# A change to a kernel

A Trainium2 kernel in raw Bass for eight cores. Each change is traced through the code before it is run; then its result is given, and at the end why.

## The inputs

The reference program's inputs, by name, type and shape, before any split over the cores:

~~~text
L0_attn_x: float32 [4, 1024, 256]
L0_attn_g_norm: float32 [256]
L0_attn_Wq: float32 [256, 2048]
L0_attn_Wkv: float32 [256, 256]
L0_attn_Wout: float32 [2048, 256]
L0_attn_g_out: float32 [256]
L0_ffn_w_gate: int8 [256, 1024]
L0_ffn_w_up: int8 [256, 1024]
L0_ffn_w_down: int8 [1024, 256]
L0_ffn_s_gate: float32 [1024]
L0_ffn_s_up: float32 [1024]
L0_ffn_s_down: float32 [256]
~~~

## The kernel

This version passes the check below. Parts that the changes do not touch are left out, as marked.

~~~python
import concourse.bass as bass
from concourse import mybir
from contextlib import ExitStack
CORES = 8
def bass_mqa_postln_swiglu_core(nc, x, g_norm, w_q, w_kv, w_out, g_out,
                                w_gate, w_up, w_down, s_gate, s_up, s_down, out):
    F32, F32R, I8 = mybir.dt.float32, mybir.dt.float32r, mybir.dt.int8
    ALU, ACT, AX = mybir.AluOpType, mybir.ActivationFunctionType, mybir.AxisListType
    w_gate, w_up, w_down = (w.bitcast(I8) for w in (w_gate, w_up, w_down))
    P = 128
    T, D = x.shape
    OWN = out.shape[0]
    DH = w_kv.shape[1] // 2
    H = w_q.shape[1] // DH
    INTER = w_gate.shape[1]
    assert DH == P and D == 2 * P and T == 2 * OWN
    C = D // P
    NT, HT = T // P, OWN // P
    W = 2 * OWN
    UH = NT // 2
    PAIRS = H // 2
    STEPS = 2 * UH
    UNITS = PAIRS * STEPS
    NB = 4
    AHEAD = 2
    KO = INTER // P
    NF = 4
    LAG = 4
    LN_EPS, L2_EPS, SCALE = 1e-5, 1e-12, 16.0
    Q_EPS = L2_EPS / (SCALE * SCALE)
    PASSES = ((0, 1), (1, 0), (0, 0))
    WHOLE = H - 2
    ITEMS = WHOLE + 4
    LAST = UNITS - STEPS
    HQ = OWN // 2
    PT = HT // 2
    HALVES = 2
    AT_Q, AT_DEN_ODD, AT_Y_ODD, AT_QT, AT_DEN_EVEN, AT_Y_EVEN = 0, 1, 2, 4, 5, 6
    x_v = x.rearrange("(g t p) d -> g p t d", p=P, t=PT)
    wq_v = w_q.rearrange("(c p) (k n) -> k p c n", p=P, k=PAIRS)
    wo_v = w_out.rearrange("(k h p) d -> k p h d", p=P, h=2)
    out_v = out.rearrange("(t p) d -> p t d", p=P)
    with ExitStack() as top:
        def sem(name):
            return top.enter_context(nc.semaphore(name))
        def sb(name, shape, dt, where=None):
            return (where or top).enter_context(nc.sbuf_tensor(name, shape, dt))
        ps_s = [top.enter_context(nc.psum_tensor(f"ps_s{i}", [P, W], F32)) for i in range(2)]
        ps_aux = top.enter_context(nc.psum_tensor("ps_aux", [P, W], F32))
        ps_out = top.enter_context(nc.psum_tensor("ps_out", [P, W], F32))
        ident = sb("ident", [P, P], F32)
        ones = sb("ones", [P, 2], F32)
        half_neg = sb("half_neg", [P, NT], F32)
        ln_eps, k_eps, q_eps = (sb(f"{n}_eps", [P, NT], F32) for n in ("ln", "k", "q"))
        silu_out = sb("silu_out", [P, 1], F32)
        stats = sb("stats", [P, NT, 6], F32)
        mv = sb("mv", [P, NT, 2], F32)
        var_eps = sb("var_eps", [P, NT], F32)
        rstd = sb("rstd", [P, NT], F32)
        sumsq = sb("sumsq", [P, NT], F32)
        sumsq_eps = sb("sumsq_eps", [P, NT], F32)
        rnorm = sb("rnorm", [P, NT], F32)
        k_sumsq = sb("k_sumsq", [P, NT], F32)
        k_sumsq_eps = sb("k_sumsq_eps", [P, NT], F32)
        k_rnorms = sb("k_rnorms", [P, NT], F32)
        g_col = sb("g_col", [P, C], F32)
        g_out_b = sb("g_out_b", [P, D], F32)
        wkv = [sb(f"wkv_{s}", [P, C, 2 * DH], F32R) for s in ("hi", "lo")]
        wq_raw = [sb(f"wq_raw{i}", [P, C, 2 * DH], F32) for i in range(2)]
        wq = [[sb(f"wq{i}_{s}", [P, C, 2 * DH], F32R) for s in ("hi", "lo")] for i in range(2)]
        wo_raw = [sb(f"wo_raw{i}", [P, 2, D], F32) for i in range(2)]
        wo = [[sb(f"wo{i}_{s}", [P, 2, D], F32R) for s in ("hi", "lo")] for i in range(2)]
        x_own = sb("x_own", [P, HT, D], F32)
        xnT = [sb(f"xnT_{s}", [P, C, T], F32R) for s in ("hi", "lo")]
        kT = [sb(f"kT_{s}", [P, T], F32R) for s in ("hi", "lo")]
        v = [sb(f"v_{s}", [P, NT, DH], F32R) for s in ("hi", "lo")]
        qT = [[sb(f"qT{i}_{s}", [P, 2, OWN], F32R) for s in ("hi", "lo")] for i in range(2)]
        sum_a, sum_b = sb("sum_a", [P, W], F32), sb("sum_b", [P, W], F32)
        fold_b = sb("fold_b", [P, OWN], F32)
        p_sum = [sb(f"p_sum{i}", [P, OWN], F32) for i in range(2)]
        rden = sb("rden", [P, 2, HT], F32)
        oT = [[sb(f"oT{i}_{s}", [P, OWN], F32R) for s in ("hi", "lo")] for i in range(2)]
        acc_y = sb("acc_y", [P, HT, D], F32)
        wi8 = [sb(f"wi8_{s}", [P, C, INTER], I8) for s in ("gate", "up")]
        wd8 = sb("wd8", [P, KO, D], I8)
# ... lines 86 to 88 left out
        with ExitStack() as early:
            x_other = sb("x_other", [P, HT, D], F32, early)
            xhat = sb("xhat", [P, NT, D], F32, early)
            k32 = sb("k32", [P, NT, DH], F32, early)
            k_sq = sb("k_sq", [P, NT, DH], F32, early)
            warm = sb("warm", [P, OWN], F32R, early)
            wkv_raw = sb("wkv_raw", [P, C, 2 * DH], F32, early)
        wg = [sb(f"w_{s}", [P, C, INTER], F32R) for s in ("gate", "up")]
        wd = sb("w_down", [P, KO, D], F32R)
        with ExitStack() as attn:
            p32 = [sb(f"p32_{i}", [P, W], F32, attn) for i in range(NB)]
            p_hi = [sb(f"p_hi{i}", [P, W], F32R, attn) for i in range(NB)]
            p_lo = [sb(f"p_lo{i}", [P, W], F32R, attn) for i in range(NB)]
            q32, q_sq = sb("q32", [P, W], F32, attn), sb("q_sq", [P, W], F32, attn)
        x2 = sb("x2", [P, HT, D], F32)
        x2T = [sb(f"x2T_{s}", [P, C, OWN], F32R) for s in ("hi", "lo")]
        silu = [sb(f"silu{i}", [P, HQ], F32) for i in range(NF)]
        h32 = [sb(f"h32_{i}", [P, HQ], F32) for i in range(NF)]
        h = [sb(f"h_{s}", [P, KO, OWN], F32R) for s in ("hi", "lo")]
        y = sb("y", [P, HT, D], F32)
        const_ready, warm_ready = sem("const_ready"), sem("warm_ready")
        x_loaded = [sem(f"x_loaded{g}") for g in range(NT // PT)]
        wkv_loaded, g_loaded, f_loaded, g_out_loaded = map(sem, ("wkv_loaded", "g_loaded", "f_loaded", "g_out_loaded"))
        wq_loaded = [sem(f"wq_loaded{i}") for i in range(2)]
        wo_loaded = [sem(f"wo_loaded{i}") for i in range(2)]
        wkv_hi, wkv_lo, wq_hi, wq_lo, wo_hi, wo_lo = map(sem, ("wkv_hi", "wkv_lo", "wq_hi", "wq_lo", "wo_hi", "wo_lo"))
        x_stats, x_mv, x_eps, x_rstd, x_hat = map(sem, ("x_stats", "x_mv", "x_eps", "x_rstd", "x_hat"))
        xt_mm, xt_hi, xt_lo = map(sem, ("xt_mm", "xt_hi", "xt_lo"))
        kv_mm, k_squared, v_hi, v_lo, k_sum, k_eps_added, k_rnorm, k_normed = map(
            sem, ("kv_mm", "k_squared", "v_hi", "v_lo", "k_sum", "k_eps_added", "k_rnorm", "k_normed"))
        kt_mm, kt_hi, kt_lo = map(sem, ("kt_mm", "kt_hi", "kt_lo"))
        q_mm, q_squared, q_copied, q_sum, q_eps_added, q_rnorm, q_normed = map(
            sem, ("q_mm", "q_squared", "q_copied", "q_sum", "q_eps_added", "q_rnorm", "q_normed"))
        qt_mm, qt_hi, qt_lo = map(sem, ("qt_mm", "qt_hi", "qt_lo"))
        s_mm, p_hi_done, p_lo_done, pv_mm = map(sem, ("s_mm", "p_hi_done", "p_lo_done", "pv_mm"))
# ... lines 124 to 130 left out
        gu_mm, silu_done, h_done, h_hi, down_mm = map(sem, ("gu_mm", "silu_done", "h_done", "h_hi", "down_mm"))
        y_scaled, y_sum, y_mv, y_eps, y_rstd, y_done, y_stored = map(
            sem, ("y_scaled", "y_sum", "y_mv", "y_eps", "y_rstd", "y_done", "y_stored"))
        h_lo = [sem(f"h_lo{u}") for u in range(HALVES * KO)]
        y_stats = [sem(f"y_stats{t}") for t in range(HT)]
        CONSTS, F_DMAS, F_CASTS = 7, 6, 6
        AT_START, AT_X, AT_KEYS, AT_NORM, AT_TURN = 11, (2, 4), 2, 8, 2
        def item_of(n):
            if n < LAST:
                return n // UH, n % UH
            return WHOLE + (n - LAST) // 2, (n - LAST) % 2
        def columns(e):
            if e < WHOLE:
                return slice(0, OWN)
            g = (e - WHOLE) // 2
            return slice(g * HQ, (g + 1) * HQ)
        def tiles(e):
            return range(columns(e).start // P, columns(e).stop // P)
        def bank(e):
            c = columns(e)
            return slice((e % 2) * OWN + c.start, (e % 2) * OWN + c.stop)
        def units_done(e):
            return UH * (e + 1) if e < WHOLE else LAST + 2 * (e - WHOLE + 1)
        def den_ps(e):
            start = 0 if e < WHOLE else OWN
            return ps_aux[:, start:start + 2 * len(tiles(e))].rearrange("p (t n) -> p t n", n=2)
        def y_ps(e):
            return ps_aux if e < ITEMS - 1 else ps_out
        def half(i):
            return slice(i * HT, (i + 1) * HT)
        def keys(i):
            return slice(i * OWN, (i + 1) * OWN)
        def x_tiles(g):
            return (x_own, x_other)[g // 2][:, (g % 2) * PT:(g % 2 + 1) * PT, :]
        def x_cols(g):
            return slice(g * HQ, (g + 1) * HQ)
        def xt_ps(g):
            return (ps_s[0], ps_aux)[g // 2][:, (g % 2) * OWN:(g % 2 + 1) * OWN].rearrange("p (c t) -> p c t", c=C)
        def q_step(k, hd=1):
            return hd + 1 if k == 0 else k + 2
        def q_sums(of, k, hd):
            return of[:, :] if k else of[:, :].rearrange("p (t h) -> p h t", h=2)[:, hd]
        def q_units(of, k, hd):
            return (of[:, :].rearrange("p (n d) -> p n d", d=DH) if k else
                    of[:, :].rearrange("p (t h d) -> p h t d", h=2, d=DH)[:, hd])
        def down_out(t):
            return (ps_out, ps_aux)[t // PT][:, (t % PT) * OWN:(t % PT) * OWN + D]
        def x2t_ps(g):
            return (ps_s[1], ps_aux)[g][:, OWN:W].rearrange("p (c t) -> p c t", c=C)
        def gate_up_ps(u, m):
            start = (u % 2) * OWN + m * HQ
            return ps_s[(u // 2) % 2][:, start:start + HQ]
        def chunk(u):
            return divmod(u, KO)
        block = top.enter_context(nc.Block())
        @block.sync
        def _(sp):
            for g in range(2):
                sp.dma_start(x_tiles(g), x_v[g]).then_inc(x_loaded[g], 16)
            sp.dma_start(wq_raw[0][:, :, :], wq_v[0]).then_inc(wq_loaded[0], 16)
            sp.dma_start(wkv_raw[:, :, :], w_kv.rearrange("(c p) n -> p c n", p=P)).then_inc(wkv_loaded, 16)
            for g in range(2, NT // PT):
                sp.dma_start(x_tiles(g), x_v[g]).then_inc(x_loaded[g], 16)
            sp.dma_start(wq_raw[1][:, :, :], wq_v[1]).then_inc(wq_loaded[1], 16)
            for k in range(2):
                sp.dma_start(wo_raw[k][:, :, :], wo_v[k]).then_inc(wo_loaded[k], 16)
            sp.dma_start(wi8[0][:, :, :], w_gate.rearrange("(c p) n -> p c n", p=P)).then_inc(f_loaded, 16)
            sp.dma_start(wi8[1][:, :, :], w_up.rearrange("(c p) n -> p c n", p=P)).then_inc(f_loaded, 16)
            sp.dma_start(wd8[:, :, :], w_down.rearrange("(k p) n -> p k n", p=P)).then_inc(f_loaded, 16)
            sp.dma_start(sg_col[:, :], s_gate.rearrange("(k p) -> p k", p=P), allow_slow_non_contiguous=True).then_inc(f_loaded, 16)
            sp.dma_start(su_col[:, :], s_up.rearrange("(k p) -> p k", p=P), allow_slow_non_contiguous=True).then_inc(f_loaded, 16)
            sp.dma_start(sd_b[:, :], s_down.rearrange("(a d) -> a d", a=1).partition_broadcast(P)).then_inc(f_loaded, 16)
            sp.dma_start(g_out_b[:, :], g_out.rearrange("(a d) -> a d", a=1).partition_broadcast(P)).then_inc(g_out_loaded, 16)
            for k in range(2, PAIRS):
                sp.wait_ge(wq_lo, k - 1)
                sp.dma_start(wq_raw[k % 2][:, :, :], wq_v[k]).then_inc(wq_loaded[k % 2], 16)
                sp.wait_ge(wo_lo, k - 1)
                sp.dma_start(wo_raw[k % 2][:, :, :], wo_v[k]).then_inc(wo_loaded[k % 2], 16)
            for t in range(HT):
                sp.wait_ge(y_done, t + 1)
                sp.dma_start(out_v[:, t, :], y[:, t, :]).then_inc(y_stored, 16)
            sp.wait_ge(y_stored, 16 * HT)
        @block.gpsimd
        def _(pool):
            nc.gpsimd.memset(ident[:, :], 0.0).then_inc(const_ready, 1)
            nc.gpsimd.memset(ones[:, :], 1.0).then_inc(const_ready, 1)
            nc.gpsimd.memset(half_neg[:, :], -0.5).then_inc(const_ready, 1)
            for to, eps in ((ln_eps, LN_EPS), (k_eps, L2_EPS), (q_eps, Q_EPS)):
                nc.gpsimd.memset(to[:, :], eps).then_inc(const_ready, 1)
            pool.wait_ge(const_ready, CONSTS - 1)
            nc.gpsimd.affine_select(out=ident[:, :], in_=ident[:, :], compare_op=ALU.not_equal, fill=1.0,
                                    base=0, pattern=[[-1, P]], channel_multiplier=1).then_inc(const_ready, 1)
            def rsqrt(to, eps_to, of, eps, cols, ready, added, done, value):
                n = cols.stop - cols.start
                pool.wait_ge(ready, value)
                nc.gpsimd.tensor_tensor(eps_to[:, cols], of, eps[:, 0:n], ALU.add).then_inc(added, 1)
                pool.wait_ge(added, value)
                nc.gpsimd.tensor_tensor(to[:, cols], eps_to[:, cols], half_neg[:, 0:n], ALU.pow).then_inc(done, 1)
            def x_rstds(g):
                tiles_g = slice(g * PT, (g + 1) * PT)
                rsqrt(rstd, var_eps, mv[:, tiles_g, 1], ln_eps, tiles_g, x_mv, x_eps, x_rstd, g + 1)
            def k_rsqrt(i):
                rsqrt(k_rnorms, k_sumsq_eps, k_sumsq[:, half(i)], k_eps, half(i), k_sum, k_eps_added, k_rnorm, i + 1)
            def q_rsqrt(k, hd=1):
                pool.wait_ge(q_sum, q_step(k, hd))
                n = NT if k else HT
                nc.gpsimd.tensor_tensor(q_sums(sumsq_eps, k, hd), q_sums(sumsq, k, hd), q_eps[:, 0:n], ALU.add).then_inc(q_eps_added, 1)
                pool.wait_ge(q_eps_added, q_step(k, hd))
                nc.gpsimd.tensor_tensor(q_sums(rnorm, k, hd), q_sums(sumsq_eps, k, hd), half_neg[:, 0:n], ALU.pow).then_inc(q_rnorm, 1)
            def wq_split(k):
                pool.wait_ge(wq_hi, k + 1)
                nc.gpsimd.tensor_tensor(wq[k % 2][1][:, :, :], wq_raw[k % 2][:, :, :], wq[k % 2][0][:, :, :], ALU.subtract).then_inc(wq_lo, 1)
            for g in range(2):
                x_rstds(g)
            wq_split(0)
            pool.wait_ge(wkv_hi, 1)
            nc.gpsimd.tensor_tensor(wkv[1][:, :, :], wkv_raw[:, :, :], wkv[0][:, :, :], ALU.subtract).then_inc(wkv_lo, 1)
            for g in range(2, NT // PT):
                x_rstds(g)
            q_rsqrt(0, 0)
            k_rsqrt(0)
            q_rsqrt(0, 1)
            wq_split(1)
            k_rsqrt(1)
            for k in range(PAIRS - 1):
                q_rsqrt(k + 1)
            def row_rstds(g, i):
                cols = slice(g * PT, (g + 1) * PT)
                rsqrt(rstd, var_eps, mv[:, cols, 1], ln_eps, cols, post_mv, post_eps, post_rstd, 2 * g + i + 1)
            for g in range(HALVES):
                for i in range(2):
                    row_rstds(g, i)
            for t in range(HT):
                rsqrt(rstd, var_eps, mv[:, t:t + 1, 1], ln_eps, slice(t, t + 1), y_mv, y_eps, y_rstd, t + 1)
        @block.scalar
        def _(act):
            def wq_split(k):
                act.wait_ge(wq_loaded[k % 2], 16 * (k // 2 + 1))
                if k >= 2:
                    act.wait_ge(q_mm, k - 1)
                act.activation(wq[k % 2][0][:, :, :], wq_raw[k % 2][:, :, :], ACT.Copy).then_inc(wq_hi, 1)
            def wo_split(k):
                act.wait_ge(wo_loaded[k % 2], 16 * (k // 2 + 1))
                if k >= 2:
                    act.wait_ge(y_mm, 2 * (k - 1))
                act.activation(wo[k % 2][0][:, :, :], wo_raw[k % 2][:, :, :], ACT.Copy).then_inc(wo_hi, 1)
            def cast(i):
                if i < 4:
                    to, of = wg[i // 2][:, i % 2, :], wi8[i // 2][:, i % 2, :]
                else:
                    to, of = (w[:, (i - 4) * (KO // 2):(i - 3) * (KO // 2), :] for w in (wd, wd8))
                act.activation(to, of, ACT.Copy).then_inc(f_cast, 1)
            def x_evac(g):
                act.wait_ge(xt_mm, g + 1)
                for c in range(C):
                    ins = act.activation(xnT[0][:, c, x_cols(g)], xt_ps(g)[:, c, :], ACT.Copy, scale=g_col[:, c:c + 1])
                ins.then_inc(xt_hi, 1)
            def kv_evac(i, ps):
                act.wait_ge(kv_mm, i + 1)
                kv = ps[:, :].rearrange("p (t n) -> p t n", n=2 * DH)
                act.activation(k_sq[:, half(i), :], kv[:, :, 0:DH], ACT.Square).then_inc(k_squared, 1)
                act.activation(v[0][:, half(i), :], kv[:, :, DH:2 * DH], ACT.Copy).then_inc(v_hi, 1)
            def kt_evac(i, ps):
                act.wait_ge(kt_mm, i + 1)
                act.activation(kT[0][:, keys(i)], ps, ACT.Copy).then_inc(kt_hi, 1)
            def q_evac(k, ps):
                act.wait_ge(q_mm, k + 1)
                act.activation(q_sq[:, :], ps[:, :], ACT.Square).then_inc(q_squared, 1)
                act.activation(q32[:, :], ps[:, :], ACT.Copy).then_inc(q_copied, 1)
            def qt_evac(k, hd, ps):
                act.wait_ge(qt_mm, 2 * k + hd + 1)
                act.activation(qT[k % 2][0][:, hd, :], ps, ACT.Copy).then_inc(qt_hi, 1)
            def exps(n):
                act.wait_ge(s_mm, n + 1)
                if n >= NB:
                    act.wait_ge(pv_mm, n + 1 - NB)
                    e, j = item_of(n - NB)
                    if e < WHOLE:
                        act.wait_ge(a_done, 3 * e + max(j, 1))
                    else:
                        act.wait_ge(half_done, e - WHOLE + 1)
                act.activation(p32[n % NB][:, :], ps_s[n % 2][:, :], ACT.Exp, scale=SCALE)
                act.activation(p_hi[n % NB][:, :], ps_s[n % 2][:, :], ACT.Exp, scale=SCALE).then_inc(p_hi_done, 1)
            def out_split(e):
                act.wait_ge(pv_mm, units_done(e))
                if e >= 2:
                    act.wait_ge(y_mm, e - 1)
                act.activation(oT[e % 2][0][:, columns(e)], ps_out[:, bank(e)], ACT.Copy).then_inc(ot_hi, 1)
            act.dma_start(g_col[:, :], g_norm.rearrange("(c p) -> p c", p=P), allow_slow_non_contiguous=True).then_inc(g_loaded, 16)
            wq_split(0)
            act.wait_ge(wkv_loaded, 16)
            act.activation(wkv[0][:, :, :], wkv_raw[:, :, :], ACT.Copy).then_inc(wkv_hi, 1)
            act.wait_ge(g_loaded, 16)
            for g in range(2):
                x_evac(g)
            wq_split(1)
            q_evac(0, ps_s[1])
            for g in range(2, NT // PT):
                x_evac(g)
            kv_evac(0, ps_out)
            qt_evac(0, 0, ps_s[0][:, 0:OWN])
            kt_evac(0, ps_s[1][:, 0:OWN])
            kv_evac(1, ps_aux)
            qt_evac(0, 1, ps_s[1][:, OWN:W])
            exps(0)
            kt_evac(1, ps_out[:, OWN:W])
            exps(1)
            wo_split(0)
            for k in range(PAIRS - 1):
                for s in range(STEPS):
                    n = STEPS * k + s + AHEAD
                    if s == 0 and k >= 1:
                        out_split(2 * k - 1)
                    if s == 0 and k + 2 < PAIRS:
                        wq_split(k + 2)
                    if s == UH:
                        out_split(2 * k)
                        for hd in range(2):
                            qt_evac(k + 1, hd, ps_aux[:, hd * OWN:(hd + 1) * OWN])
                    if s == AT_Q:
                        q_evac(k + 1, ps_aux)
                    exps(n)
                    if s == 5:
                        wo_split(k + 1)
                    if k == 1 and s == 1:
                        act.wait_ge(f_loaded, 16 * F_DMAS)
                    if k >= 1 and s in (1, 7) and 2 * (k - 1) + s // 6 < F_CASTS:
# ... lines 358 to 370 left out
            def x2_evac(g):
                act.wait_ge(x2t_mm, g + 1)
                act.activation(x2T[0][:, :, g * HQ:(g + 1) * HQ], x2t_ps(g), ACT.Copy).then_inc(x2t_hi, 1)
            def hidden_hi(u):
                g, o = chunk(u)
                act.wait_ge(h_done, u + 1)
                act.activation(h[0][:, o, g * HQ:(g + 1) * HQ], h32[u % NF][:, :], ACT.Copy).then_inc(h_hi, 1)
# ... lines 378 to 390 left out
        def _(dve):
            def x_norm(g):
                dve.wait_ge(x_loaded[g], 16)
                for t in range(PT):
                    ins = nc.vector.bn_stats(stats[:, g * PT + t, :], x_tiles(g)[:, t, :])
                ins.then_inc(x_stats, 1)
                dve.wait_ge(x_stats, g + 1)
                for t in range(g * PT, (g + 1) * PT):
                    ins = nc.vector.bn_aggr(mv[:, t, :], stats[:, t, :])
                ins.then_inc(x_mv, 1)
            def x_apply(g):
                dve.wait_ge(x_rstd, g + 1)
                for t in range(PT):
                    n = g * PT + t
                    ins = nc.vector.tensor_scalar(xhat[:, n, :], x_tiles(g)[:, t, :], mv[:, n, 0:1], rstd[:, n:n + 1],
                                                  ALU.subtract, ALU.mult)
                ins.then_inc(x_hat, 1)
            def x_split(g):
                dve.wait_ge(xt_hi, g + 1)
                for c in range(C):
                    ins = nc.vector.scalar_tensor_tensor(out=xnT[1][:, c, x_cols(g)], in0=xt_ps(g)[:, c, :],
                                                         scalar=g_col[:, c:c + 1], in1=xnT[0][:, c, x_cols(g)],
                                                         op0=ALU.mult, op1=ALU.subtract)
                ins.then_inc(xt_lo, 1)
            def k_norm_sum(i):
                dve.wait_ge(k_squared, i + 1)
                nc.vector.tensor_reduce(k_sumsq[:, half(i)], k_sq[:, half(i), :], AX.X, ALU.add).then_inc(k_sum, 1)
            def k_norm(i, ps):
                dve.wait_ge(k_rnorm, i + 1)
                dve.wait_ge(v_hi, i + 1)
                kv = ps[:, :].rearrange("p (t n) -> p t n", n=2 * DH)
                nc.vector.tensor_tensor(k32[:, half(i), :], kv[:, :, 0:DH],
                                        k_rnorms[:, half(i)].unsqueeze(2).broadcast_to((P, HT, DH)), ALU.mult).then_inc(k_normed, 1)
            def v_split(i, ps):
                dve.wait_ge(v_hi, i + 1)
                kv = ps[:, :].rearrange("p (t n) -> p t n", n=2 * DH)
                nc.vector.tensor_tensor(v[1][:, half(i), :], kv[:, :, DH:2 * DH], v[0][:, half(i), :], ALU.subtract).then_inc(v_lo, 1)
            def kt_split(i, ps):
                dve.wait_ge(kt_hi, i + 1)
                nc.vector.tensor_tensor(kT[1][:, keys(i)], ps, kT[0][:, keys(i)], ALU.subtract).then_inc(kt_lo, 1)
            def q_norm_sum(k, hd=1):
                dve.wait_ge(q_squared, k + 1)
                if k >= 1:
                    dve.wait_ge(q_rnorm, q_step(k - 1))
                nc.vector.tensor_reduce(q_sums(sumsq, k, hd), q_units(q_sq, k, hd), AX.X, ALU.add).then_inc(q_sum, 1)
            def q_norm(k, hd=1):
                dve.wait_ge(q_rnorm, q_step(k, hd))
                dve.wait_ge(q_copied, k + 1)
                n = NT if k else HT
                nc.vector.tensor_tensor(q_units(q32, k, hd), q_units(q32, k, hd),
                                        q_sums(rnorm, k, hd).unsqueeze(2).broadcast_to((P, n, DH)), ALU.mult).then_inc(q_normed, 1)
            def qt_split(k, hd, ps):
                dve.wait_ge(qt_hi, 2 * k + hd + 1)
                nc.vector.tensor_tensor(qT[k % 2][1][:, hd, :], ps, qT[k % 2][0][:, hd, :], ALU.subtract).then_inc(qt_lo, 1)
            def p_split(n):
                dve.wait_ge(p_hi_done, n + 1)
                if n >= NB:
                    dve.wait_ge(pv_mm, n + 1 - NB)
                nc.vector.tensor_tensor(p_lo[n % NB][:, :], p32[n % NB][:, :], p_hi[n % NB][:, :], ALU.subtract).then_inc(p_lo_done, 1)
            def sum_first_units(e):
                if e >= 1:
                    dve.wait_ge(p_summed, e)
                nc.vector.tensor_tensor(sum_a[:, :], p32[0][:, :], p32[1][:, :], ALU.add).then_inc(a_done, 1)
            def sum_unit(e, j):
                dve.wait_ge(a_done, 3 * e + j - 1)
                nc.vector.tensor_tensor(sum_a[:, :], sum_a[:, :], p32[j][:, :], ALU.add).then_inc(a_done, 1)
            def sum_fold(e):
                dve.wait_ge(a_done, 3 * e + 3)
                if e >= 2:
                    dve.wait_ge(den_mm, e - 1)
                nc.vector.tensor_tensor(p_sum[e % 2][:, :], sum_a[:, 0:OWN], sum_a[:, OWN:W], ALU.add).then_inc(p_summed, 1)
            def wq_split(k):
                dve.wait_ge(wq_hi, k + 1)
                nc.vector.tensor_tensor(wq[k % 2][1][:, :, :], wq_raw[k % 2][:, :, :], wq[k % 2][0][:, :, :], ALU.subtract).then_inc(wq_lo, 1)
            def wo_split(k):
                dve.wait_ge(wo_hi, k + 1)
                nc.vector.tensor_tensor(wo[k % 2][1][:, :, :], wo_raw[k % 2][:, :, :], wo[k % 2][0][:, :, :], ALU.subtract).then_inc(wo_lo, 1)
            def den_inverse(e):
                dve.wait_ge(den_mm, e + 1)
                ts = tiles(e)
                nc.vector.reciprocal(rden[:, e % 2, ts.start:ts.stop], den_ps(e)[:, :, 0]).then_inc(den_inv, 1)
            def out_split(e):
                dve.wait_ge(ot_hi, e + 1)
                nc.vector.tensor_tensor(oT[e % 2][1][:, columns(e)], ps_out[:, bank(e)], oT[e % 2][0][:, columns(e)], ALU.subtract).then_inc(ot_lo, 1)
            def y_tile(e, t):
                first = (t - tiles(e).start) * D
                ps, r = y_ps(e)[:, first:first + D], rden[:, e % 2, t:t + 1]
                if e == 0:
                    return nc.vector.tensor_scalar(acc_y[:, t, :], ps, r, None, ALU.mult)
                return nc.vector.scalar_tensor_tensor(out=acc_y[:, t, :], in0=ps, scalar=r, in1=acc_y[:, t, :], op0=ALU.mult, op1=ALU.add)
            def y_add(e):
                dve.wait_ge(y_mm, e + 1)
                dve.wait_ge(den_inv, e + 1)
                if e >= 1:
                    dve.wait_ge(y_added, e)
                for t in tiles(e):
                    ins = y_tile(e, t)
                ins.then_inc(y_added, 1)
            nc.vector.memset(warm[:, :].bitcast(F32), 1.0).then_inc(warm_ready, 1)
            for g in range(2):
                x_norm(g)
            for g in range(2):
                x_apply(g)
            dve.wait_ge(g_loaded, 16)
            x_norm(2)
            for g in range(2):
                x_split(g)
            x_norm(3)
            for g in range(2, NT // PT):
                x_apply(g)
            for hd in range(2):
                q_norm_sum(0, hd)
            x_split(2)
            q_norm(0, 0)
            k_norm_sum(0)
            x_split(3)
            qt_split(0, 0, ps_s[0][:, 0:OWN])
            k_norm(0, ps_out)
            q_norm(0, 1)
            kt_split(0, ps_s[1][:, 0:OWN])
            k_norm_sum(1)
            v_split(0, ps_out)
            qt_split(0, 1, ps_s[1][:, OWN:W])
            k_norm(1, ps_aux)
            v_split(1, ps_aux)
            p_split(0)
            kt_split(1, ps_out[:, OWN:W])
            p_split(1)
            sum_first_units(0)
            wo_split(0)
            for k in range(PAIRS - 1):
                for s in range(STEPS):
                    n = STEPS * k + s + AHEAD
                    if s == 0:
                        if k >= 1:
                            out_split(2 * k - 1)
                        q_norm_sum(k + 1)
                    if s == 1 and k >= 1:
                        den_inverse(2 * k - 1)
                    if s == 2 and k >= 1:
                        y_add(2 * k - 1)
                    if s == 2:
                        q_norm(k + 1)
                    if s == UH:
                        out_split(2 * k)
                        for hd in range(2):
                            qt_split(k + 1, hd, ps_aux[:, hd * OWN:(hd + 1) * OWN])
                    if s == AT_DEN_EVEN:
                        den_inverse(2 * k)
# ... lines 540 to 561 left out
            def rows_step(g, after, one):
                nonlocal steps
                if after:
                    dve.wait_ge(post_step, after)
                for t in range(g * PT, (g + 1) * PT):
                    ins = one(t)
                ins.then_inc(post_step, 1)
                steps += 1
                return steps
            def rows_stats(g, after):
                return rows_step(g, after, lambda t: nc.vector.bn_stats(stats[:, t, :], acc_y[:, t, :]))
            def rows_moments(g, after):
                dve.wait_ge(post_step, after)
                for t in range(g * PT, (g + 1) * PT):
                    ins = nc.vector.bn_aggr(mv[:, t, :], stats[:, t, :])
                ins.then_inc(post_mv, 1)
            def rows_centre(g):
                dve.wait_ge(post_mv, 2 * g + 1)
                dve.wait_ge(g_out_loaded, 16)
                return rows_step(g, 0, lambda t: nc.vector.scalar_tensor_tensor(
                    out=acc_y[:, t, :], in0=acc_y[:, t, :], scalar=mv[:, t, 0:1], in1=g_out_b[:, :], op0=ALU.subtract, op1=ALU.mult))
            def rows_residual(g, after):
                dve.wait_ge(post_rstd, 2 * g + 1)
                return rows_step(g, after, lambda t: nc.vector.scalar_tensor_tensor(
                    out=acc_y[:, t, :], in0=acc_y[:, t, :], scalar=rstd[:, t:t + 1], in1=x_own[:, t, :], op0=ALU.mult, op1=ALU.add))
            def rows_norm(g):
                dve.wait_ge(post_rstd, 2 * g + 2)
                for t in range(g * PT, (g + 1) * PT):
                    ins = nc.vector.tensor_scalar(x2[:, t, :], acc_y[:, t, :], mv[:, t, 0:1], rstd[:, t:t + 1], ALU.subtract, ALU.mult)
                ins.then_inc(x2_done, 1)
            def x2_split(g):
                dve.wait_ge(x2t_hi, g + 1)
                to = slice(g * HQ, (g + 1) * HQ)
                nc.vector.tensor_tensor(x2T[1][:, :, to], x2t_ps(g), x2T[0][:, :, to], ALU.subtract).then_inc(x2t_lo, 1)
            def sum_half(e):
                i = e - WHOLE
                dve.wait_ge(p_hi_done, units_done(e))
                if i:
                    dve.wait_ge(half_folded, i)
                first = NB * (i % 2) // 2
                nc.vector.tensor_tensor(sum_b[:, :], p32[first][:, :], p32[first + 1][:, :], ALU.add).then_inc(half_done, 1)
            def fold_half(e):
                i = e - WHOLE
                dve.wait_ge(half_done, i + 1)
                dve.wait_ge(p_summed, e)
                nc.vector.tensor_tensor(fold_b[:, :], sum_b[:, 0:OWN], sum_b[:, OWN:W], ALU.add).then_inc(half_folded, 1)
                dve.wait_ge(half_folded, i + 1)
                dve.wait_ge(den_mm, e - 1)
                nc.vector.tensor_tensor(p_sum[e % 2][:, 0:HQ], fold_b[:, 0:HQ], fold_b[:, HQ:OWN], ALU.add).then_inc(p_summed, 1)
# ... lines 611 to 645 left out
            def hidden(u):
                dve.wait_ge(silu_done, u + 1)
                if u >= NF:
                    dve.wait_ge(h_lo[u - NF], 1)
                nc.vector.scalar_tensor_tensor(out=h32[u % NF][:, :], in0=gate_up_ps(u, 1), scalar=su_col[:, u % KO:u % KO + 1],
                                               in1=silu[u % NF][:, :], op0=ALU.mult, op1=ALU.mult).then_inc(h_done, 1)
            def hidden_lo(u):
                g, o = chunk(u)
                dve.wait_ge(h_hi, u + 1)
                to = slice(g * HQ, (g + 1) * HQ)
                nc.vector.tensor_tensor(h[1][:, o, to], h32[u % NF][:, :], h[0][:, o, to], ALU.subtract).then_inc(h_lo[u], 1)
# ... lines 657 to 682 left out
            def y_scale(t):
                dve.wait_ge(down_mm, t + 1)
                nc.vector.tensor_tensor(y[:, t, :], down_out(t), sd_b[:, :], ALU.mult).then_inc(y_scaled, 1)
            def y_residual(t):
                dve.wait_ge(y_scaled, t + 1)
                nc.vector.tensor_tensor(y[:, t, :], y[:, t, :], x2[:, t, :], ALU.add).then_inc(y_sum, 1)
            def y_moments(t):
                dve.wait_ge(y_sum, t + 1)
                nc.vector.bn_stats(stats[:, t, :], y[:, t, :]).then_inc(y_stats[t], 1)
                dve.wait_ge(y_stats[t], 1)
                nc.vector.bn_aggr(mv[:, t, :], stats[:, t, :]).then_inc(y_mv, 1)
            def y_norm(t):
                dve.wait_ge(y_rstd, t + 1)
                nc.vector.tensor_scalar(y[:, t, :], y[:, t, :], mv[:, t, 0:1], rstd[:, t:t + 1], ALU.subtract, ALU.mult).then_inc(y_done, 1)
# ... lines 697 to 705 left out
                if u == KO + 2:
                    y_scale(1)
                    y_residual(1)
                if u == KO + 3:
                    y_moments(1)
                if u in (KO + 4, KO + 5):
                    y_norm(u - KO - 4)
            hidden_lo(2 * KO - 1)
            for t in range(PT, HT):
                y_scale(t)
                y_residual(t)
                y_moments(t)
            for t in range(PT, HT):
                y_norm(t)
        @block.tensor
        def _(pe):
            def x_transpose(g):
                pe.wait_ge(x_hat, g + 1)
                for t in range(PT):
                    for c in range(C):
                        ins = pe.transpose(xt_ps(g)[:, c, t * P:(t + 1) * P], xhat[:, g * PT + t, c * P:(c + 1) * P], ident[:, :])
                ins.then_inc(xt_mm, 1)
            def kv_project(i, ps):
                pe.wait_ge(wkv_lo, 1)
                for t in range(HT):
                    if t % PT == 0:
                        pe.wait_ge(xt_lo, (i * HT + t) // PT + 1)
                    for c in range(C):
                        for m, (a, w) in enumerate(PASSES):
                            ins = pe.matmul(ps[:, t * 2 * DH:(t + 1) * 2 * DH], xnT[a][:, c, (i * HT + t) * P:(i * HT + t + 1) * P],
                                            wkv[w][:, c, :], start=(c == 0 and m == 0), stop=(c == C - 1 and m == 2))
                ins.then_inc(kv_mm, 1)
            def k_transpose(i, ps):
                pe.wait_ge(k_normed, i + 1)
                for t in range(HT):
                    ins = pe.transpose(ps[:, t * P:(t + 1) * P], k32[:, i * HT + t, :], ident[:, :])
                ins.then_inc(kt_mm, 1)
            def q_project(k, ps):
                pe.wait_ge(wq_lo, k + 1)
                for t in range(HT):
                    if k == 0 and t % PT == 0:
                        pe.wait_ge(xt_lo, t // PT + 1)
                    for c in range(C):
                        for m, (a, w) in enumerate(PASSES):
                            ins = pe.matmul(ps[:, t * 2 * DH:(t + 1) * 2 * DH], xnT[a][:, c, t * P:(t + 1) * P],
                                            wq[k % 2][w][:, c, :], start=(c == 0 and m == 0), stop=(c == C - 1 and m == 2))
                ins.then_inc(q_mm, 1)
            def q_transpose(k, hd, ps):
                pe.wait_ge(q_normed, q_step(k, hd))
                for t in range(HT):
                    ins = pe.transpose(ps[:, t * P:(t + 1) * P], q32[:, (2 * t + hd) * DH:(2 * t + hd + 1) * DH], ident[:, :])
                ins.then_inc(qt_mm, 1)
            def scores(n):
                k = n // STEPS
                if n < LAST and n % UH == 0:
                    pe.wait_ge(qt_lo, n // UH + 1)
                if n == LAST:
                    pe.wait_ge(qt_lo, H)
                if n == 0:
                    pe.wait_ge(kt_lo, 1)
                if n == UH // 2:
                    pe.wait_ge(kt_lo, 2)
                if n >= 2:
                    pe.wait_ge(p_hi_done, n - 1)
                q, per = columns(item_of(n)[0]), W // len(tiles(item_of(n)[0])) // P
                j0, hd = per * item_of(n)[1], item_of(n)[0] % 2
                for j in range(per):
                    for m, (a, w) in enumerate(PASSES):
                        ins = pe.matmul(ps_s[n % 2][:, j * (W // per):(j + 1) * (W // per)], kT[a][:, (j0 + j) * P:(j0 + j + 1) * P],
                                        qT[k % 2][w][:, hd, q], start=(m == 0), stop=(m == 2))
                ins.then_inc(s_mm, 1)
            def second(n):
# ... lines 778 to 780 left out
                if n in (0, UH // 2):
                    pe.wait_ge(v_lo, 1 if n == 0 else 2)
                if i == 0 and e >= 2:
                    pe.wait_ge(ot_lo, e - 1)
                for j in range(per):
                    t = per * i + j
                    for m, (a, w) in enumerate(((1, 0), (0, 0), (0, 1))):
                        ins = pe.matmul(ps_out[:, q], v[a][:, t, :], (p_hi, p_lo)[w][n % NB][:, j * (W // per):(j + 1) * (W // per)],
                                        start=(t == 0 and m == 0), stop=(t == NT - 1 and m == 2))
                ins.then_inc(pv_mm, 1)
            def denominators(e):
                pe.wait_ge(p_summed, e + 1)
                for i in range(len(tiles(e))):
                    ins = pe.matmul(den_ps(e)[:, i], p_sum[e % 2][:, i * P:(i + 1) * P], ones[:, :], start=True, stop=True)
                ins.then_inc(den_mm, 1)
            def project(e):
                pe.wait_ge(ot_lo, e + 1)
                pe.wait_ge(wo_lo, min(e // 2, PAIRS - 1) + 1)
                if e < ITEMS - 1:
                    pe.wait_ge(den_inv, e + 1)
                for i, t in enumerate(tiles(e)):
                    for m, (a, w) in enumerate(PASSES):
                        ins = pe.matmul(y_ps(e)[:, i * D:(i + 1) * D], oT[e % 2][a][:, t * P:(t + 1) * P],
                                        wo[min(e // 2, PAIRS - 1) % 2][w][:, e % 2, :], start=(m == 0), stop=(m == 2))
                ins.then_inc(y_mm, 1)
            def warm_up(count, ps, of):
                for n in range(count):
                    pe.matmul(ps, of[:, 0:P], of[:, 0:OWN], start=True, stop=True)
            pe.wait_ge(warm_ready, 1)
            warm_up(AT_START, ps_out[:, 0:OWN], warm)
            pe.wait_ge(const_ready, CONSTS)
            for g in range(2):
                x_transpose(g)
                warm_up(AT_X[g], ps_out[:, 0:OWN], warm)
            q_project(0, ps_s[1])
            for g in range(2, NT // PT):
                x_transpose(g)
            kv_project(0, ps_out)
            q_transpose(0, 0, ps_s[0][:, 0:OWN])
            kv_project(1, ps_aux)
            k_transpose(0, ps_s[1][:, 0:OWN])
            q_transpose(0, 1, ps_s[1][:, OWN:W])
            warm_up(AT_KEYS, ps_s[0][:, OWN:W], warm)
            scores(0)
            pe.wait_ge(qt_lo, 2)
            scores(1)
            pe.wait_ge(v_lo, 1)
            k_transpose(1, ps_out[:, OWN:W])
            for k in range(PAIRS - 1):
                for s in range(STEPS):
                    n = STEPS * k + s
                    if s == AT_Q:
                        if k >= 1:
                            pe.wait_ge(y_added, 2 * k - 1)
                        else:
                            pe.wait_ge(k_normed, 2)
                            pe.wait_ge(v_lo, 2)
                        q_project(k + 1, ps_aux)
                    scores(n + AHEAD)
                    if s == AT_DEN_ODD and k >= 1:
                        pe.wait_ge(q_copied, k + 2)
                        denominators(2 * k - 1)
                    if s == AT_Y_ODD and k >= 1:
                        project(2 * k - 1)
                    if s == AT_QT:
                        if k >= 1:
                            pe.wait_ge(y_added, 2 * k)
                        for hd in range(2):
                            q_transpose(k + 1, hd, ps_aux[:, hd * OWN:(hd + 1) * OWN])
                    if s == AT_DEN_EVEN:
                        pe.wait_ge(qt_lo, 2 * k + 4)
# ... lines 852 to 878 left out
            second(LAST + 7)
            warm_up(AT_NORM, ps_s[0][:, 0:OWN], kT[0])
            pe.wait_ge(y_added, WHOLE + 2)
            project(WHOLE + 2)
            def x2_transpose(g):
                pe.wait_ge(x2_done, g + 1)
                for c in range(C):
                    for t in range(PT):
                        ins = pe.transpose(x2t_ps(g)[:, c, t * P:(t + 1) * P], x2[:, g * PT + t, c * P:(c + 1) * P], ident[:, :])
                ins.then_inc(x2t_mm, 1)
            def gate_up(u):
                g, o = chunk(u)
                if o == 0:
                    pe.wait_ge(x2t_lo, g + 1)
                if u >= NF:
                    pe.wait_ge(h_done, u - NF + 1)
                for m in range(2):
                    for c in range(C):
                        for a in (1, 0):
                            ins = pe.matmul(gate_up_ps(u, m), wg[m][:, c, o * P:(o + 1) * P], x2T[a][:, c, g * HQ:(g + 1) * HQ],
                                            start=(c == 0 and a == 1), stop=(c == C - 1 and a == 0))
                ins.then_inc(gu_mm, 1)
            def down(u):
                g, o = chunk(u)
                pe.wait_ge(h_lo[u], 1)
                if u == 0:
                    pe.wait_ge(y_added, ITEMS)
                for t in range(g * PT, (g + 1) * PT):
                    for a in (1, 0):
                        ins = pe.matmul(down_out(t), h[a][:, o, t * P:(t + 1) * P], wd[:, o, :],
                                        start=(o == 0 and a == 1), stop=(o == KO - 1 and a == 0))
                    if o == KO - 1:
                        ins.then_inc(down_mm, 1)
            pe.wait_ge(p_hi_done, UNITS)
            x2_transpose(0)
            project(ITEMS - 1)
            warm_up(AT_TURN, ps_s[0][:, 0:OWN], kT[0])
            pe.wait_ge(f_cast, F_CASTS)
            for u in range(HALVES * KO):
# ... lines 918 to 931 left out
_INS = ['L0_attn_x', 'L0_attn_g_norm', 'L0_attn_Wq', 'L0_attn_Wkv', 'L0_attn_Wout', 'L0_attn_g_out', 'L0_ffn_w_gate',
        'L0_ffn_w_up', 'L0_ffn_w_down', 'L0_ffn_s_gate', 'L0_ffn_s_up', 'L0_ffn_s_down']
def kernel(**inputs):
# ... lines 935 to 939 left out
    for name in _INS[1:]:
        a = _np.ascontiguousarray(inputs[name])
        shared[f"in_{name}_dram"] = a.view(_np.int32) if a.dtype == _np.int8 else a
    x = _np.asarray(inputs['L0_attn_x'])
    batches, tokens, width = x.shape
# ... lines 945 to 947 left out
    for core in range(CORES):
# ... lines 949 to 953 left out
    for name in _INS:
        a = in_maps[0][f"in_{name}_dram"]
        args.append(nc.dram_tensor(f"in_{name}_dram", a.shape, _mybir.dt.from_np(a.dtype), kind="ExternalInput").ap())
    args.append(nc.dram_tensor("out_dram", (own, width), _mybir.dt.float32, kind="ExternalOutput").ap())
# ... lines 958 to 962 left out
~~~

## The check

Each version is built for the chip and then run in the instruction-level simulator with its race detector on. The run must end, and the outputs must be finite and agree with the reference within bounds. A version can fail by a data race, a semaphore race, a deadlock, NaN or inf, wrong values, a read of memory that it has not written, or a refusal by the build. The simulator fills memory that was never written with NaN and refuses most reads of bytes that still belong to an earlier tile. The race detector takes semaphore waits and drains, with what follows from them, as order. Queue order serves between TensorE's matmuls and transposes, except in the row-tile case below; on another engine it does not order a compute instruction's write after an earlier compute instruction's read, whatever the distance. It also counts as data races, when nothing orders them, two engines on one PSUM bank and 32-partition quadrant, reads included; two matmuls from different row tiles of one tiling mode into one bank and quadrant; and two Pool instructions in which different Q7 cores both read or both write the same 16 partitions, the cores being counted from each operand's start partition. A wait on an engine's compute instruction covers its earlier compute instructions. Most reads of SBUF or PSUM bytes last written under another tensor's name are refused, padding included.

## Change 1, to the kernel above

~~~diff
--- before.py
+++ after.py
@@ -36,10 +36,10 @@
     PT = HT // 2
     HALVES = 2
     AT_Q, AT_DEN_ODD, AT_Y_ODD, AT_QT, AT_DEN_EVEN, AT_Y_EVEN = 0, 1, 2, 4, 5, 6
-    x_v = x.rearrange("(g t p) d -> g p t d", p=P, t=PT)
+    x_v = x.rearrange("(g p t) d -> g p t d", p=P, t=PT)
     wq_v = w_q.rearrange("(c p) (k n) -> k p c n", p=P, k=PAIRS)
     wo_v = w_out.rearrange("(k h p) d -> k p h d", p=P, h=2)
-    out_v = out.rearrange("(t p) d -> p t d", p=P)
+    out_v = out.rearrange("(g p t) d -> g t p d", p=P, t=PT)
     with ExitStack() as top:
         def sem(name):
             return top.enter_context(nc.semaphore(name))
@@ -189,8 +189,10 @@
                 sp.dma_start(x_tiles(g), x_v[g]).then_inc(x_loaded[g], 16)
             sp.dma_start(wq_raw[0][:, :, :], wq_v[0]).then_inc(wq_loaded[0], 16)
             sp.dma_start(wkv_raw[:, :, :], w_kv.rearrange("(c p) n -> p c n", p=P)).then_inc(wkv_loaded, 16)
+            sp.wait_ge(x_loaded[1], 16)
             for g in range(2, NT // PT):
                 sp.dma_start(x_tiles(g), x_v[g]).then_inc(x_loaded[g], 16)
+            sp.wait_ge(wkv_loaded, 16)
             sp.dma_start(wq_raw[1][:, :, :], wq_v[1]).then_inc(wq_loaded[1], 16)
             for k in range(2):
                 sp.dma_start(wo_raw[k][:, :, :], wo_v[k]).then_inc(wo_loaded[k], 16)
@@ -208,7 +210,7 @@
                 sp.dma_start(wo_raw[k % 2][:, :, :], wo_v[k]).then_inc(wo_loaded[k % 2], 16)
             for t in range(HT):
                 sp.wait_ge(y_done, t + 1)
-                sp.dma_start(out_v[:, t, :], y[:, t, :]).then_inc(y_stored, 16)
+                sp.dma_start(out_v[t // PT, t % PT], y[:, t, :]).then_inc(y_stored, 16)
             sp.wait_ge(y_stored, 16 * HT)
         @block.gpsimd
         def _(pool):
@@ -248,8 +250,9 @@
             for g in range(2, NT // PT):
                 x_rstds(g)
             q_rsqrt(0, 0)
+            q_rsqrt(0, 1)
             k_rsqrt(0)
-            q_rsqrt(0, 1)
+            pool.wait_ge(q_normed, 2)
             wq_split(1)
             k_rsqrt(1)
             for k in range(PAIRS - 1):
@@ -285,17 +288,20 @@
                 for c in range(C):
                     ins = act.activation(xnT[0][:, c, x_cols(g)], xt_ps(g)[:, c, :], ACT.Copy, scale=g_col[:, c:c + 1])
                 ins.then_inc(xt_hi, 1)
-            def kv_evac(i, ps):
+            def k_square(i, ps):
                 act.wait_ge(kv_mm, i + 1)
                 kv = ps[:, :].rearrange("p (t n) -> p t n", n=2 * DH)
                 act.activation(k_sq[:, half(i), :], kv[:, :, 0:DH], ACT.Square).then_inc(k_squared, 1)
+            def v_evac(i, ps):
+                kv = ps[:, :].rearrange("p (t n) -> p t n", n=2 * DH)
                 act.activation(v[0][:, half(i), :], kv[:, :, DH:2 * DH], ACT.Copy).then_inc(v_hi, 1)
             def kt_evac(i, ps):
                 act.wait_ge(kt_mm, i + 1)
                 act.activation(kT[0][:, keys(i)], ps, ACT.Copy).then_inc(kt_hi, 1)
             def q_evac(k, ps):
                 act.wait_ge(q_mm, k + 1)
-                act.activation(q_sq[:, :], ps[:, :], ACT.Square).then_inc(q_squared, 1)
+                for hd in range(1 if k else 2):
+                    act.activation(q_units(q_sq, k, hd), q_units(ps, k, hd), ACT.Square).then_inc(q_squared, 1)
                 act.activation(q32[:, :], ps[:, :], ACT.Copy).then_inc(q_copied, 1)
             def qt_evac(k, hd, ps):
                 act.wait_ge(qt_mm, 2 * k + hd + 1)
@@ -318,20 +324,22 @@
                 act.activation(oT[e % 2][0][:, columns(e)], ps_out[:, bank(e)], ACT.Copy).then_inc(ot_hi, 1)
             act.dma_start(g_col[:, :], g_norm.rearrange("(c p) -> p c", p=P), allow_slow_non_contiguous=True).then_inc(g_loaded, 16)
             wq_split(0)
+            act.wait_ge(g_loaded, 16)
+            x_evac(0)
             act.wait_ge(wkv_loaded, 16)
             act.activation(wkv[0][:, :, :], wkv_raw[:, :, :], ACT.Copy).then_inc(wkv_hi, 1)
-            act.wait_ge(g_loaded, 16)
-            for g in range(2):
-                x_evac(g)
+            x_evac(1)
             wq_split(1)
             q_evac(0, ps_s[1])
-            for g in range(2, NT // PT):
-                x_evac(g)
-            kv_evac(0, ps_out)
+            k_square(0, ps_out)
+            x_evac(2)
             qt_evac(0, 0, ps_s[0][:, 0:OWN])
+            x_evac(3)
+            v_evac(0, ps_out)
             kt_evac(0, ps_s[1][:, 0:OWN])
-            kv_evac(1, ps_aux)
+            k_square(1, ps_aux)
             qt_evac(0, 1, ps_s[1][:, OWN:W])
+            v_evac(1, ps_aux)
             exps(0)
             kt_evac(1, ps_out[:, OWN:W])
             exps(1)
@@ -417,7 +425,6 @@
                 nc.vector.tensor_reduce(k_sumsq[:, half(i)], k_sq[:, half(i), :], AX.X, ALU.add).then_inc(k_sum, 1)
             def k_norm(i, ps):
                 dve.wait_ge(k_rnorm, i + 1)
-                dve.wait_ge(v_hi, i + 1)
                 kv = ps[:, :].rearrange("p (t n) -> p t n", n=2 * DH)
                 nc.vector.tensor_tensor(k32[:, half(i), :], kv[:, :, 0:DH],
                                         k_rnorms[:, half(i)].unsqueeze(2).broadcast_to((P, HT, DH)), ALU.mult).then_inc(k_normed, 1)
@@ -429,7 +436,7 @@
                 dve.wait_ge(kt_hi, i + 1)
                 nc.vector.tensor_tensor(kT[1][:, keys(i)], ps, kT[0][:, keys(i)], ALU.subtract).then_inc(kt_lo, 1)
             def q_norm_sum(k, hd=1):
-                dve.wait_ge(q_squared, k + 1)
+                dve.wait_ge(q_squared, q_step(k, hd))
                 if k >= 1:
                     dve.wait_ge(q_rnorm, q_step(k - 1))
                 nc.vector.tensor_reduce(q_sums(sumsq, k, hd), q_units(q_sq, k, hd), AX.X, ALU.add).then_inc(q_sum, 1)
@@ -492,25 +499,25 @@
             for g in range(2):
                 x_apply(g)
             dve.wait_ge(g_loaded, 16)
-            x_norm(2)
             for g in range(2):
                 x_split(g)
-            x_norm(3)
+            for g in range(2, NT // PT):
+                x_norm(g)
+            for hd in range(2):
+                q_norm_sum(0, hd)
             for g in range(2, NT // PT):
                 x_apply(g)
-            for hd in range(2):
-                q_norm_sum(0, hd)
-            x_split(2)
             q_norm(0, 0)
             k_norm_sum(0)
+            x_split(2)
+            qt_split(0, 0, ps_s[0][:, 0:OWN])
+            q_norm(0, 1)
+            k_norm(0, ps_out)
             x_split(3)
-            qt_split(0, 0, ps_s[0][:, 0:OWN])
-            k_norm(0, ps_out)
-            q_norm(0, 1)
             kt_split(0, ps_s[1][:, 0:OWN])
-            k_norm_sum(1)
             v_split(0, ps_out)
             qt_split(0, 1, ps_s[1][:, OWN:W])
+            k_norm_sum(1)
             k_norm(1, ps_aux)
             v_split(1, ps_aux)
             p_split(0)
@@ -725,16 +732,17 @@
                     for c in range(C):
                         ins = pe.transpose(xt_ps(g)[:, c, t * P:(t + 1) * P], xhat[:, g * PT + t, c * P:(c + 1) * P], ident[:, :])
                 ins.then_inc(xt_mm, 1)
-            def kv_project(i, ps):
+            def kv_project(i, ps, ts):
                 pe.wait_ge(wkv_lo, 1)
-                for t in range(HT):
+                for t in ts:
                     if t % PT == 0:
                         pe.wait_ge(xt_lo, (i * HT + t) // PT + 1)
                     for c in range(C):
                         for m, (a, w) in enumerate(PASSES):
                             ins = pe.matmul(ps[:, t * 2 * DH:(t + 1) * 2 * DH], xnT[a][:, c, (i * HT + t) * P:(i * HT + t + 1) * P],
                                             wkv[w][:, c, :], start=(c == 0 and m == 0), stop=(c == C - 1 and m == 2))
-                ins.then_inc(kv_mm, 1)
+                if ts.stop == HT:
+                    ins.then_inc(kv_mm, 1)
             def k_transpose(i, ps):
                 pe.wait_ge(k_normed, i + 1)
                 for t in range(HT):
@@ -813,13 +821,14 @@
                 x_transpose(g)
                 warm_up(AT_X[g], ps_out[:, 0:OWN], warm)
             q_project(0, ps_s[1])
+            kv_project(0, ps_out, range(HT))
             for g in range(2, NT // PT):
                 x_transpose(g)
-            kv_project(0, ps_out)
             q_transpose(0, 0, ps_s[0][:, 0:OWN])
-            kv_project(1, ps_aux)
+            kv_project(1, ps_aux, range(PT))
             k_transpose(0, ps_s[1][:, 0:OWN])
             q_transpose(0, 1, ps_s[1][:, OWN:W])
+            kv_project(1, ps_aux, range(PT, HT))
             warm_up(AT_KEYS, ps_s[0][:, OWN:W], warm)
             scores(0)
             pe.wait_ge(qt_lo, 2)
~~~

### Trace

1. Hunks in diff order.
 - `x_v` and `out_v` change the row-to-partition mapping; the output DMA indexes `out_v[t // PT, t % PT]`.
 - SP gains waits on `x_loaded[1]` and `wkv_loaded`.
 - Pool: `q_rsqrt(0, 1)` moves before `k_rsqrt(0)`; a wait for `q_normed` 2 precedes `wq_split(1)`.
 - ACT: `kv_evac` splits into `k_square` and `v_evac`; `q_evac` squares per head for k = 0, so `q_squared` counts differently; the prologue is reordered over `ps_s`, `ps_aux`, `ps_out`.
 - DVE: `k_norm` loses its `v_hi` wait; `q_norm_sum` waits for `q_step(k, hd)`; the prologue is reordered.
 - PE: `kv_project` takes a tile range, and `kv_mm` rises only when `ts.stop == HT`; half 0 moves before `x_transpose(2)`, and half 1 is cut in two.

2. Sizes. Four PSUM tensors `[P, W]` F32 must fit 16 KiB per partition, and the bank use `0:OWN` / `OWN:W` fits W = 1024, OWN = 512. Then T = 1024, NT = 8, HT = 4, PT = 2, HQ = 256, and each PSUM tensor has two banks, called a and b here.

3. Does the row permutation corrupt values? Group g, partition p, tile t now holds token 256g + 2p + t. Output tile 3 goes to `out_v[1, 1]`, rows 256 + 2p + 1, and `x_own` tile 3 came from those rows. Keys and values share one permutation, and the printed score code applies no positional term or mask. The shapes `[p, t, d]` and `[p, d]` match. The mapping is consistent.

4. Can the SP waits stall? `x_loaded[1]` and `wkv_loaded` each receive their 16 from DMAs already issued on SP with no wait ahead of them. Each is met, and ACT's `wq_split(1)` gets `wq_loaded[1]` afterwards.

5. `q_squared`. For k = 0 ACT raises it to 1, then 2, over `q_units(ps, 0, hd)` of shape `[P, 4, 128]`. For k = 1, `range(1)` gives one increment over all eight units, reaching 3 = `q_step(1)`. For general k the value is k + 2, matching the DVE wait. DVE writes `sumsq` for alternate columns per head, and Pool reads only its head's columns after `q_sum` 1 or 2. Counts and bytes agree.

6. Can the new Pool wait close a cycle? `q_normed` 2 comes from DVE `q_norm(0, 1)`, which needs `q_rnorm` 2 (already issued on Pool), `qt_hi` 1 and `xt_hi` 3. ACT produces `xt_hi` 3 in `x_evac(2)`, then `qt_hi` 1, from PE's `xt_mm` 3 and `qt_mm` 1. PE's `q_transpose(0, 0)` needs `q_normed` 1 only. None needs `wq_lo` 2, whose first PE use is `q_project(1)`. No cycle.

7. PE writes into `ps_aux`. `kv_project(1, ps_aux, range(PT))` writes columns 0:512, bank a, after `xt_lo` 3; `x_evac(2)` and `x_split(2)` have finished there. ACT and DVE may still read bank b for group 3, a different bank. Tiles 2 and 3 wait for `xt_lo` 4 before writing bank b, and `kv_mm` then becomes 2. Within a bank each tile's accumulation ends before the next start flag, so cleared `has_written` bits do no harm.

8. PE writes into `ps_s`. `q_transpose(0, 0)` writes `ps_s[0]` bank a, whose readers ended by `xt_lo` 1. `k_transpose(0)` writes `ps_s[1]` bank a after `k_normed` 1; DVE had passed `q_copied` 1 in `q_norm(0, 0)`, so both ACT squares and the copy are over. `q_transpose(0, 1)` takes bank b under `q_normed` 2. `scores(0)` has `qt_lo` 1 and `scores(1)` has `qt_lo` 2 and `kt_lo` 1, which cover the readers.

9. The removed wait on `v_hi` in `k_norm`: what was it holding? `k_norm(0, ps_out)` reads `kv[:, :, 0:DH]` for four tiles, columns 0:128, 256:384, 512:640 and 768:896, so both banks of `ps_out`. `v_evac(0, ps_out)` reads `kv[:, :, DH:2 * DH]`, columns 128:256 and so on, also both banks. All 128 partitions take part. The Trainium skill's PSUM bank collision section counts ScalarE read against VectorE read on one bank and quadrant as a collision even at disjoint columns, so disjoint halves are no defence.

10. Does something else order them, `v_evac(0)` first? DVE reaches `k_norm(0)` after `q_norm(0, 0)`, `k_norm_sum(0)`, `x_split(2)`, `qt_split(0, 0)`, `q_norm(0, 1)`. Its ACT-side waits are `k_squared` 1, `xt_hi` 3, `qt_hi` 1 and `q_copied` 1. In the ACT list `k_square(0)`, `x_evac(2)`, `qt_evac(0, 0)`, `x_evac(3)`, `v_evac(0)`, all of these increments precede `v_evac(0)`. `k_rnorm` 1 depends on `k_sum` 1 and earlier Pool work, including `wq_hi` 1 and `wkv_hi` 1; none follows the value copy. The first DVE wait on `v_hi` is in `v_split(0)`, later.

11. The other direction, `k_norm(0)` first? `v_evac` has no wait of its own. ACT's last waits before it are `xt_mm` 4 and `qt_mm` 1. PE issues `x_transpose(3)` after `x_hat` 4, a DVE instruction ahead of `k_norm(0)`; `qt_mm` 1 follows `q_normed` 1, also ahead of it. ACT first learns of `k_normed` 1 through `kt_mm` 1 in `kt_evac(0)`, after `v_evac(0)`. So neither direction is ordered: two engines read `ps_out` banks a and b with nothing between them.

12. Half 1. `k_norm(1, ps_aux)` follows `k_rnorm` 2 and `qt_hi` 2; `v_evac(1, ps_aux)` follows `kv_mm` 2 and `qt_mm` 2. `qt_evac(0, 1)` precedes `v_evac(1)` on ACT, and `qt_mm` 2 rests on `q_normed` 2, before `k_norm(1)`. The same unordered pair appears on both `ps_aux` banks.

13. Remaining reads. `k_transpose(1)` overwrites `ps_out` bank b after `v_lo` 1, which covers `k_norm(0)` and `v_evac(0)`. `q_project(1)` waits for `k_normed` 2 and `v_lo` 2. Both are covered.

14. Weighing: values, counts and progress hold, and no new buffer or illegal operand appears. The one fault is the dropped `v_hi` wait, which leaves ACT's value copy and DVE's key normalisation free to meet in `ps_out`, then again in `ps_aux`. A detector that takes only waits and drains as order should report a PSUM bank conflict, first on `ps_out`. The forecast is a data race.

Verdict before the run: it fails with a data race (chance of passing: 5 in 100).

### Result

The version failed with a data race.

~~~text
PsumBankConflict: PSUM bank conflict (core 0): DVE READ(ps_out) and the earlier Activation READ(ps_out) both use PSUM bank 6, partitions 0-31, and nothing orders them: the earlier instruction is Activation instruction #18 and engine DVE is only synchronized with Activation instructions through #15.
Prior Instruction I-244 : ACT Activation out=[dt.float32r@v_hi_set:[[1024, 128], [1, 512]]] in=[dt.float32@ps_out_set+128:[[1024, 128], [256, 4], [1, 128]], 0, 1, 0] func=ActivationFunctionType.Copy  update:S[v_hi]++1
Current Instruction I-859 : DVE TensorTensor wait:S[k_rnorm]>=1 out=[dt.float32@k32_set:[[1024, 128], [1, 512]]] in=[dt.float32@ps_out_set:[[1024, 128], [256, 4], [1, 128]], dt.float32@k_rnorms_set:[[8, 128], [1, 4], [0, 128]]] op=AluOpType.mult  update:S[k_normed]++1
~~~

## Trying a fix

Step 9 names this fault. Current I-859 is `k_norm(0, ps_out)`, waiting only for `k_rnorm`; prior I-244, Activation #18, is `v_evac(0, ps_out)`. DVE is synchronized through #15 only. Step 12 has the `ps_aux` twin, so the shared wait on `v_hi` must return.

~~~diff
--- before.py
+++ after.py
@@ -426,4 +426,5 @@
             def k_norm(i, ps):
                 dve.wait_ge(k_rnorm, i + 1)
+                dve.wait_ge(v_hi, i + 1)
                 kv = ps[:, :].rearrange("p (t n) -> p t n", n=2 * DH)
                 nc.vector.tensor_tensor(k32[:, half(i), :], kv[:, :, 0:DH],
~~~

`v_hi` 1 and 2 put each value copy before `k_norm` on the same banks. No cycle appears: `v_evac(0)` needs `xt_mm` 4 and `qt_mm` 1, whose DVE work is ahead; `v_evac(1)` needs `kv_mm` 2 and `qt_mm` 2, resting on `k_normed` 1, `xt_lo` 4 and `q_normed` 2, all before `k_norm(1)`. The other reordered bank uses looked ordered, so a hidden second race is the smaller risk. Chance of passing: 91 in 100.

The patched version passed the check.

The run confirms that with the `v_hi` wait back in `k_norm` the version meets the check, though it was not run on a chip. The patch cures the fault for both halves with one line. It gives up the dropped wait: `k_norm(0)` now follows the value copy and, through ACT's queue, `x_evac(3)`. Untested alternative: `act.wait_ge(k_normed, i + 1)` in `v_evac`. No run isolates the change's other hunks.

## Why change 1 failed

The rule is in the check's text and on the Trainium skill's PSUM page: two engines on one bank and 32-partition quadrant need an order, reads included. Before the change, `dve.wait_ge(v_hi, i + 1)` in `k_norm` protected this pair.

A chip would be harmed when the reads overlap: that page measured ScalarE against VectorE reads as a collision with wrong data and status 1004.

The trace in hindsight. Steps 9 to 11 decided it, and they hold: the lost wait, the shared banks at disjoint columns, and the missing order in both directions. Their list of ACT work fits the report: `qt_evac(0, 0)` is the last instruction DVE has waited for, and the two activations of `x_evac(3)` stand between it and the copy. The failing run settles the `ps_out` pair only. The `ps_aux` pair of step 12 was never reported alone; the index `i + 1` covers it in the patched version. The pass is consistent with steps 3 to 6 on the row mapping, the SP and Pool waits and the `q_squared` counts, which that version keeps. The sizes in step 2 fit the report's patterns.

To carry over. When a change removes a wait between two engines' accesses to PSUM, reads included, or moves one of those accesses, list the banks and 32-partition quadrants each access pattern spans. Where both share a bank and quadrant, look for another wait or drain that orders the two; disjoint columns of one bank do not protect them.
